# Selective state-space scan block followed by a mixture-of-experts feed-forward layer

A Trainium2 kernel in raw Bass, and a series of changes to it. Each change is traced through the code, then its result is given.

The kernel runs a software pipeline over sequences: each `beat` scans sequence b, runs the expert layer of sequence b - 1 and prepares sequence b + 1, in 72 positions that PE, VectorE and ScalarE each walk in their own instruction stream. PE shows each drive (step `pos + FIRST`) and row of C in PSUM, VectorE scans a drive against the decays and multiplies by C, GpSimd adds the terms into `y_acc`, and ScalarE makes decays, GELUs and the copies between preparation stages. The ten preparation stages pass through the shared PSUM tile `misc` and the shared SBUF tile `rest`, and the tuples `PREP_AT` and `prep_at` set the position at which each engine runs its share. The sync queue writes bf16 parts of B to DRAM, spreads them by quarters into two `b_spread` buffers, and loads `u_rows` and `c_parts`. Semaphore counts that grow by a fixed amount per sequence order all of this, so a wait placed ahead of work that its own poster needs would stop the machine.

## The inputs

The reference program's inputs, by name, type and shape:

~~~text
L0_attn_x: float32 [8, 512, 128]
L0_attn_norm_w: float32 [128]
L0_attn_x_proj_w: float32 [136, 128]
L0_attn_dt_proj_w: float32 [128, 8]
L0_attn_dt_proj_b: float32 [128]
L0_attn_A_log: float32 [128, 64]
L0_attn_D: float32 [128]
L0_attn_out_proj_w: float32 [128, 128]
L0_ffn_w_gate: float32 [8, 128]
L0_ffn_W1: float32 [8, 128, 512]
L0_ffn_b1: float32 [8, 512]
L0_ffn_W2: float32 [8, 512, 128]
L0_ffn_b2: float32 [8, 128]
~~~

## The kernel

This version passes the check below. Parts that the changes do not touch are left out, as marked.

~~~python
from collections import namedtuple
from contextlib import ExitStack
import concourse.bass as bass
from concourse import mybir
ALU = mybir.AluOpType
ACT = mybir.ActivationFunctionType
AXIS_X = mybir.AxisListType.X
F32 = mybir.dt.float32
BF16 = mybir.dt.bfloat16
P = 128
DIM = 128
STATE = 64
CHUNK = 64
TOK = 512
TILES = TOK // P
CHUNKS = TOK // CHUNK
DT_RANK = 8
EXPERTS = 8
HID = 512
KT = HID // P
C_GROUP = 32
C_GROUPS = STATE // C_GROUP
PARTS = 3
GROUP = 8
GROUPS = STATE // GROUP
QUARTER = 16
QUARTERS = STATE // QUARTER
BLOCK = 16
BLOCKS = TOK // BLOCK
PAIRS = P // BLOCK
PLANES = 4
GELU_RING = 4
LN_EPS = 1e-5
RMS_EPS = 1e-6
STEPS = STATE + GROUP
FIRST = GROUP
EXPERT_AT = [4, 12, 21, 29, 37, 46, 54, 62]
UP_AT = (0, 1, 3, 4)
DOWN_AT = (5, 6, 7, 8)
ADD_AT = 8
Moments = namedtuple("Moments", "stats mean_sum mean_gap squares mean gap_part within var var_eps rstd")
def wait_for(eng, sem, count):
    if isinstance(count, int) and count <= 0:
        return
    eng.wait_ge(sem, count)
def sandwich_kernel(nc, x, norm_w, x_proj_wT, dt_proj_wT, dt_proj_b, A_log, D, out_proj_wT,
                    w_gateT, W1, b1, W2, b2, ident_in, earlier_in, out):
    B = x.shape[0]
    x_dram = x.rearrange("b (j p) d -> b p j d", p=P)
    out_dram = out.rearrange("b (j p) d -> b p j d", p=P)
    b_planes = [nc.dram_tensor(f"b_planes{i}", [PLANES, QUARTERS, BLOCK, BLOCKS * QUARTER], BF16, kind="Internal").ap()
                for i in range(2)]
    with ExitStack() as ctx:
        def sb(name, shape, dt=F32):
            return ctx.enter_context(nc.sbuf_tensor(name, shape, dt))
        def bank(name):
            return ctx.enter_context(nc.psum_tensor(name, [P, TOK], F32))
        def sem(name):
            return ctx.enter_context(nc.semaphore(name))
# ... lines 60 to 80 left out
        def moments(name):
            return Moments(*[sb(f"{name}_{part}", [P, TILES, 6] if part == "stats" else [P, TILES])
                             for part in Moments._fields])
        row_moments = moments("row")
        ffn_moments_of = moments("ffn")
        rms_t = sb("rms_t", [P, TILES])
        rms_v = sb("rms_v", [P, TILES])
# ... lines 88 to 118 left out
        c_parts = [[sb(f"c_parts{i}_{g}", [PARTS * C_GROUP, TOK], BF16) for g in range(C_GROUPS)] for i in range(2)]
        b_part = [sb(f"b_part{s}", [P, QUARTERS, TILES, QUARTER], BF16) for s in range(PARTS)]
        u_part = [sb(f"u_part{s}", [P, TILES, DIM], BF16) for s in range(PARTS)]
        u_rows = sb("u_rows", [P, BLOCKS, DIM], BF16)
# ... lines 123 to 136 left out
        misc_tok = misc[:, :].rearrange("p (j d) -> p j d", j=TILES)
        misc_b = misc[:, 0:TILES * STATE].rearrange("p (j g n) -> p j g n", j=TILES, g=QUARTERS)
        rest_b = rest[:, 0:TILES * STATE].rearrange("p (j g n) -> p j g n", j=TILES, g=QUARTERS)
        rest_tok = rest[:, :].rearrange("p (j d) -> p j d", j=TILES)
        misc_gate = misc[:, 0:TILES * EXPERTS].rearrange("p (j e) -> p j e", j=TILES)
# ... lines 142 to 177 left out
        b_stored = sem("b_stored")
        u_turned = sem("u_turned")
        u_hi_ready = sem("u_hi_ready")
        u_rest_ready = sem("u_rest_ready")
        u_mid_ready = sem("u_mid_ready")
        u_lo_ready = sem("u_lo_ready")
        u_rows_in = sem("u_rows_in")
        spread_in = [sem(f"spread_in{i}") for i in range(2)]
# ... lines 186 to 245 left out
        def beats(eng, start, beat):
            start(0, 0)
            beat(0, 0, 0, ffn=False)
            with eng.Fori(1, B // 2) as i:
                beat(2 * i - 1, i - 1, 1)
                beat(2 * i, i, 0)
            beat(B - 1, B // 2 - 1, 1, more=False)
            beat(B, B // 2, 0, scan=False, more=False)
        WEIGHTS = 13
        U_LOADS = 7
        SPREAD_LOADS = BLOCK
        @block.sync
        def _(sp):
# ... lines 259 to 262 left out
            sp.dma_start(w_norm[:, :], norm_w.rearrange("(p a) -> p a", a=1)).then_inc(weights_in, 16)
            sp.dma_start(w_xproj[:, :], x_proj_wT).then_inc(weights_in, 16)
            sp.dma_start(w_dt[:, :], dt_proj_wT).then_inc(weights_in, 16)
            sp.dma_start(b_dt[:, :], dt_proj_b.rearrange("(p a) -> p a", a=1)).then_inc(weights_in, 16)
            sp.dma_start(a_log[:, :], A_log).then_inc(weights_in, 16)
            sp.dma_start(d_skip[:, :], D.rearrange("(p a) -> p a", a=1)).then_inc(weights_in, 16)
            sp.dma_start(w_out[:, :], out_proj_wT).then_inc(weights_in, 16)
            sp.dma_start(w_gate[:, :], w_gateT).then_inc(weights_in, 16)
            sp.dma_start(earlier[:, :, :], earlier_in).then_inc(weights_in, 16)
            sp.dma_start(x_in[1][:, :, :], x_dram[1]).then_inc(x_loaded[1], 16)
            def spread(g, par, k, only=range(BLOCK)):
                for t in only:
                    planes = b_planes[par][:, k, t, :].rearrange("(a s) x -> a s x", a=1).to_broadcast([2, PLANES, BLOCKS * QUARTER])
                    sp.dma_start(b_spread[k % 2][t:P:BLOCK, t, :, :].rearrange("s q n -> s (q n)"),
                                 planes).then_inc(spread_in[k % 2], 16)
            def c_parts_of(g, par):
                sp.wait_ge(c_lo_ready, g + 1)
                for n in range(C_GROUPS):
                    for s, part in enumerate((c_hi, c_mid, c_lo)):
                        sp.dma_start(c_parts[par][n][C_GROUP * s:C_GROUP * (s + 1), :],
                                     part[C_GROUP * n:C_GROUP * (n + 1), :]).then_inc(c_parts_in, 16)
            def b_planes_of(g, par):
                sp.wait_ge(b_lo_ready, g + 1)
                for plane, s in enumerate((0, 1, 2, 0)):
                    for k in range(QUARTERS):
                        sp.dma_start(b_planes[par][plane, k].rearrange("t (w x) -> (t w) x", w=CHUNKS),
                                     b_part[s][:, k, :, :].rearrange("p j n -> p (j n)")).then_inc(b_stored, 16)
            def u_rows_of(g):
                for pair, s in enumerate((0, 0, 0, 2, 1, 1, 1)):
                    sp.dma_start(u_rows[BLOCK * pair:BLOCK * (pair + 1), :, :].rearrange("t (w j) d -> t w (j d)", w=CHUNKS),
                                 u_part[s][:, :, :].rearrange("p j d -> p (j d)")).then_inc(u_rows_in, 16)
            c_parts_of(0, 0)
            b_planes_of(0, 0)
            sp.wait_ge(spread_zeroed, 1)
            sp.wait_ge(b_stored, 16 * PLANES * QUARTERS)
            spread(0, 0, 0)
            sp.wait_ge(u_lo_ready, 1)
            u_rows_of(0)
            spread(0, 0, 1)
            sp.dma_start(w_up[:, :, :], W1.rearrange("e p h -> p e h")).then_inc(ffn_in, 16)
            sp.dma_start(b_up[:, :, :], b1).then_inc(ffn_in, 16)
            for e in range(EXPERTS):
                sp.dma_start(w_down[:, e, :, :], W2[e].rearrange("(k p) d -> p k d", p=P)).then_inc(ffn_in, 16)
            sp.dma_start(b_down[:, :], b2).then_inc(ffn_in, 16)
            def start(b, par):
                pass
            def beat(b, half, par, ffn=True, scan=True, more=True):
                if ffn and more:
                    nxt = b + 1 if isinstance(b, int) else sp.snap(b + 1)
                    sp.wait_ge(mid_sum, b)
                    sp.dma_start(x_in[1 - par][:, :, :], x_dram[bass.ds(nxt, 1)].rearrange("a p j d -> (a p) j d")
                                 ).then_inc(x_loaded[1 - par], 16)
                if scan:
                    for k in range(2, QUARTERS):
                        sp.wait_ge(drive_shown, b * STATE + (k - 1) * QUARTER)
                        spread(b, par, k)
                if more:
                    c_parts_of(b + 1, 1 - par)
                    b_planes_of(b + 1, 1 - par)
                    sp.wait_ge(b_stored, 16 * PLANES * QUARTERS * (b + 2))
                    sp.wait_ge(u_lo_ready, b + 2)
                    spread(b + 1, 1 - par, 0)
                    sp.wait_ge(drive_shown, (b + 1) * STATE)
                    u_rows_of(b + 1)
                    spread(b + 1, 1 - par, 1, range(BLOCK if isinstance(b, int) and b == 0 else BLOCK - 1))
                if ffn:
                    done = b - 1 if isinstance(b, int) else sp.snap(b - 1)
                    sp.wait_ge(out_ready, b)
                    sp.dma_start(out_dram[bass.ds(done, 1)].rearrange("a p j d -> (a p) j d"), out_tile[:, :, :]
                                 ).then_inc(out_stored, 16)
                    sp.wait_ge(out_stored, 16 * b)
                if more and ffn:
                    spread(b + 1, 1 - par, 1, range(BLOCK - 1, BLOCK))
            beats(sp, start, beat)
        FFN_LOADS = 3 + EXPERTS
        PREP_AT = (5, 9, 25, 28, 34, 37, 44, 47, 53, 56)
        @block.gpsimd
        def _(pool):
            nc.gpsimd.memset(rms_eps[:, :], RMS_EPS)
            nc.gpsimd.memset(minus_half[:, :], -0.5).then_inc(half_set, 1)
            pool.wait_ge(half_set, 1)
            def power(m, var_sem, rstd_sem, count):
                pool.wait_ge(var_sem, count)
                nc.gpsimd.tensor_tensor(m.rstd[:, :], m.var_eps[:, :], minus_half[:, :], ALU.pow).then_inc(rstd_sem, 1)
            def prep_rstd(g):
                m = row_moments
                power(m, in_var, in_rstd, g + 1)
                pool.wait_ge(in_rstd, g + 1)
                nc.gpsimd.tensor_tensor(rms_t[:, :], m.rstd[:, :], m.rstd[:, :], ALU.mult).then_inc(in_rstd2, 1)
                pool.wait_ge(in_rstd2, g + 1)
                nc.gpsimd.tensor_tensor(rms_v[:, :], rms_t[:, :], m.var[:, :], ALU.mult).then_inc(in_rstd2v, 1)
                pool.wait_ge(in_rstd2v, g + 1)
                nc.gpsimd.tensor_tensor(rms_e[:, :], rms_v[:, :], rms_eps[:, :], ALU.add).then_inc(in_rms_e, 1)
                pool.wait_ge(in_rms_e, g + 1)
                nc.gpsimd.tensor_tensor(rms[:, :], rms_e[:, :], minus_half[:, :], ALU.pow).then_inc(in_rms, 1)
                pool.wait_ge(in_rms, g + 1)
                nc.gpsimd.tensor_tensor(rstd_rms[:, :], rms[:, :], m.rstd[:, :], ALU.mult).then_inc(in_scales, 1)
            prep_rstd(0)
            def start(b, par):
                pass
            def beat(b, half, par, ffn=True, scan=True, more=True):
                if scan:
                    pool.wait_ge(skip_ready, b + 1)
                    for n in range(STATE):
                        done = b * STATE + n
                        pool.wait_ge(term_ready, done + 1)
                        wait_for(pool, term_added, done)
                        nc.gpsimd.tensor_tensor(y_acc[par][:, :], y_acc[par][:, :], term[n % 4][:, :],
                                                ALU.add).then_inc(term_added, 1)
                        if more and n == PREP_AT[0] + 1:
                            prep_rstd(b + 1)
                    power(row_moments, attn_var, attn_rstd, b + 1)
                    power(row_moments, mid_var, mid_rstd, b + 1)
                if ffn:
                    power(ffn_moments_of, ffn_var, ffn_rstd, b)
            beats(pool, start, beat)
        @block.scalar
        def _(act):
            act.wait_ge(weights_in, 16 * WEIGHTS)
            nc.scalar.activation(a_exp[:, :], a_log[:, :], ACT.Exp).then_inc(a_exp_done, 1)
            act.wait_ge(a_exp_done, 1)
            nc.scalar.mul(a_neg[:, :], a_exp[:, :], -1.0).then_inc(a_ready, 1)
            def prep(g, par, at):
                if at == 0:
                    act.wait_ge(zn_turned, g + 1)
                    wait_for(act, drive_input_ready, g)
                    nc.scalar.activation(xnT[:, :], misc[:, :], ACT.Copy, scale=w_norm[:, :])
                    nc.scalar.activation(xn_blocks[:, :].rearrange("p (j t w) -> p w j t", j=TILES, t=BLOCK),
                                         misc[:, :].rearrange("p (w j t) -> p w j t", w=CHUNKS, j=TILES),
                                         ACT.Copy, scale=w_norm[:, :]).then_inc(xn_ready, 1)
                if at == 1:
                    act.wait_ge(z_turned, g + 1)
                    wait_for(act, attn_ready, g - 1)
                    nc.scalar.activation(y_acc[par][:, :], misc[:, :], ACT.Copy, scale=d_skip[:, :]).then_inc(skip_ready, 1)
                if at == 2:
                    act.wait_ge(c_ready, g + 1)
                    wait_for(act, c_parts_in, 16 * PARTS * C_GROUPS * g)
                    nc.scalar.copy(c_hi[:, :], misc[0:STATE, :]).then_inc(c_hi_ready, 1)
                if at == 3:
                    act.wait_ge(c_rest_ready, g + 1)
                    nc.scalar.copy(c_mid[:, :], rest[0:STATE, :]).then_inc(c_mid_ready, 1)
                if at == 4:
                    act.wait_ge(b_ready, g + 1)
                    wait_for(act, b_stored, 16 * PLANES * QUARTERS * g)
                    nc.scalar.copy(b_part[0][:, :, :, :].rearrange("p g j n -> p j g n"), misc_b).then_inc(b_hi_ready, 1)
                if at == 5:
                    act.wait_ge(b_rest_ready, g + 1)
                    nc.scalar.copy(b_part[1][:, :, :, :].rearrange("p g j n -> p j g n"), rest_b).then_inc(b_mid_ready, 1)
                if at == 6:
                    act.wait_ge(low_ready, g + 1)
                    nc.scalar.copy(low, misc[0:DT_RANK, :]).then_inc(low_copied, 1)
                if at == 8:
                    act.wait_ge(u_turned, g + 1)
                    wait_for(act, u_rows_in, 16 * U_LOADS * g)
                    nc.scalar.copy(u_part[0][:, :, :], misc_tok).then_inc(u_hi_ready, 1)
                if at == 9:
                    act.wait_ge(u_rest_ready, g + 1)
                    nc.scalar.copy(u_part[1][:, :, :], rest_tok).then_inc(u_mid_ready, 1)
                if at == 7:
                    act.wait_ge(soft_split, g + 1)
                    nc.scalar.activation(soft_abs[:, :], misc[:, :], ACT.Abs, bias=b_dt[:, :]).then_inc(abs_ready, 1)
                    act.wait_ge(abs_ready, g + 1)
                    nc.scalar.activation(soft_abs[:, :], soft_abs[:, :], ACT.Exp, scale=-1.0).then_inc(soft_exp_ready, 1)
                    act.wait_ge(soft_exp_ready, g + 1)
                    nc.scalar.activation(soft_abs[:, :], soft_abs[:, :], ACT.Ln, bias=1.0).then_inc(soft_ready, 1)
            for at in range(10):
                prep(0, 0, at)
            def decays(r, par, g, first, last):
                for n in range(GROUP * g + first, GROUP * g + last):
                    out = decay[g % 2][:, :].rearrange("p (c n t) -> p c n t", n=GROUP, t=CHUNK)
                    nc.scalar.activation(out[:, :, n % GROUP, 1:CHUNK],
                                         delta[par][:, :].rearrange("p (c t) -> p c t", t=CHUNK)[:, :, 1:CHUNK],
                                         ACT.Exp, scale=a_neg[:, n:n + 1]).then_inc(decay_ready, 1)
            def start(b, par):
                act.wait_ge(delta_ready, b + 1)
                act.wait_ge(decay_zeroed, 1)
                decays(b, par, 0, 0, GROUP)
                decays(b, par, 1, 0, GROUP)
            prep_at = (16, 19, 24, 27, 33, 35, 41, 45, 51, 54)
            decays_at = (0, 8, 16, 24, 32, 40, 49, 57)
            def beat(b, half, par, ffn=True, scan=True, more=True):
                f = b - 1
                def gelu(e, k):
                    unit = f * EXPERTS * KT + e * KT + k
                    act.wait_ge(h_shown, unit + 1)
                    if e > 0:
                        act.wait_ge(y_added, unit + 1 - GELU_RING)
                    nc.scalar.activation(hidden[k % GELU_RING][:, :], h_bank[k % 2][:, :], ACT.Gelu,
                                         bias=b_up[:, e, k:k + 1]).then_inc(hidden_ready, 1)
                if ffn:
                    act.wait_ge(ffn_in, 16 * FFN_LOADS)
                for pos in range(STEPS):
                    for j, at in enumerate(decays_at):
                        first = 2 * (pos - at)
                        if first not in range(0, GROUP, 2):
                            continue
                        if j + 2 < GROUPS and scan:
                            g = j + 2
                            if first == 0:
                                act.wait_ge(scanned, b * STATE + GROUP * (g - 1))
                            decays(b, par, g, first, first + 2)
                        elif j + 2 >= GROUPS and more:
                            g = j + 2 - GROUPS
                            if first == 0 and g == 0:
                                act.wait_ge(delta_ready, b + 2)
                            if first == 0:
                                act.wait_ge(scanned, (b + 1) * STATE + GROUP * (g - 1))
                            decays(b + 1, 1 - par, g, first, first + 2)
                    if ffn and pos == 1:
                        act.wait_ge(z2_turned, f + 1)
                        nc.scalar.copy(z2T[:, :], misc[:, :]).then_inc(z2T_ready, 1)
                    if ffn and pos == 3:
                        act.wait_ge(gate_l_ready, f + 1)
                        nc.scalar.activation(gate_e[:, :, :], gate_l[:, :, :], ACT.Exp).then_inc(gate_e_ready, 1)
                    if more and pos in prep_at:
                        prep(b + 1, 1 - par, prep_at.index(pos))
                    if ffn and pos in EXPERT_AT:
                        for k in range(KT):
                            gelu(EXPERT_AT.index(pos), k)
                    if ffn and pos == 8:
                        act.wait_ge(combine_turned, f + 1)
                        nc.scalar.copy(combineT, misc[0:EXPERTS, :]).then_inc(combineT_ready, 1)
                    if ffn and pos == 10:
                        act.wait_ge(bias_shown, f + 1)
                        nc.scalar.copy(ffn_acc[:, :, :], misc_tok).then_inc(ffn_acc_set, 1)
            beats(act, start, beat)
        @block.tensor
        def _(pe):
            pe.wait_ge(weights_in, 16 * WEIGHTS)
            pe.wait_ge(select_built, 1)
            def block_tokens(tile, j):
                return tile[:, j * P:(j + 1) * P]
            def prep(g, at, after_post):
# ... lines 496 to 513 left out
                if at == 3:
                    pe.wait_ge(c_hi_ready, g + 1)
                    pe.wait_ge(c_rest_ready, g + 1)
                    for j in range(TILES):
                        last = nc.tensor.matmul(misc_b[:, j, :, :], block_tokens(xn_blocks, j), w_xproj[:, DT_RANK:DT_RANK + STATE],
                                                start=True, stop=True)
                    last.then_inc(b_ready, 1)
                if at == 4:
                    pe.wait_ge(b_hi_ready, g + 1)
                    pe.wait_ge(b_rest_ready, g + 1)
                    nc.tensor.matmul(misc[0:DT_RANK, :], w_xproj[:, 0:DT_RANK], xnT[:, :], start=True, stop=True).then_inc(low_ready, 1)
                if at == 5:
                    pe.wait_ge(low_copied, g + 1)
                    nc.tensor.matmul(misc[:, :], w_dt[:, :], low, start=True, stop=True).then_inc(dt_ready, 1)
                if at == 6:
                    pe.wait_ge(drive_input_ready, g + 1)
                    pe.wait_ge(soft_split, g + 1)
                    pe.wait_ge(abs_ready, g + 1)
                    for j in range(TILES):
                        last = nc.tensor.transpose(misc[:, j * P:(j + 1) * P], block_tokens(delta_x, j), ident[:, :])
                    last.then_inc(u_turned, 1)
            for at in range(7):
                prep(0, at, False)
            def show_drive(r, step):
                g, w = step // GROUP, step % CHUNKS
                k, first = GROUP * g // QUARTER, GROUP * g % QUARTER
                if w == 0 and first == 0:
                    pe.wait_ge(spread_in[k % 2], 16 * SPREAD_LOADS * (2 * r + k // 2 + 1))
                wait_for(pe, scanned, r * STATE + step - 1)
                bank_view = drive[step % 2][:, :].rearrange("p (n j t) -> p j n t", n=GROUP, j=TILES)
                for j in range(TILES):
                    q = TILES * w + j
                    last = nc.tensor.matmul(bank_view[:, j, :, :], u_rows[:, q, :],
                                            b_spread[k % 2][:, :, q, first:first + GROUP].rearrange("p t n -> p n t"),
                                            start=True, stop=True)
                last.then_inc(drive_shown, 1)
            def show_c(r, par, n):
                wait_for(pe, term_ready, r * STATE + n - 1)
                nc.tensor.matmul(c_rows[n % 2][:, :],
                                 select[:, n % C_GROUP:n % C_GROUP + 1].to_broadcast([PARTS * C_GROUP, P]),
                                 c_parts[par][n // C_GROUP][:, :], start=True, stop=True).then_inc(c_shown, 1)
            def states(r, par, step):
                if step == 0:
                    pe.wait_ge(c_parts_in, 16 * PARTS * C_GROUPS * (r + 1))
                    pe.wait_ge(u_rows_in, 16 * U_LOADS * (r + 1))
                if step < STATE:
                    show_drive(r, step)
                if step >= GROUP:
                    show_c(r, par, step - GROUP)
            def start(b, par):
                for step in range(FIRST):
                    states(b, par, step)
            prep_at = (14, 18, 22, 30, 38, 43, 50)
            def beat(b, half, par, ffn=True, scan=True, more=True):
                f = b - 1
                def up(e, k):
                    unit = f * EXPERTS * KT + e * KT + k
                    if e > 0 or k >= 2:
                        pe.wait_ge(hidden_ready, unit - 1)
                    nc.tensor.matmul(h_bank[k % 2][:, :], w_up[:, e, k * P:(k + 1) * P], z2T[:, :],
                                     start=True, stop=True).then_inc(h_shown, 1)
                def down(e, k):
                    unit = f * EXPERTS * KT + e * KT + k
                    pe.wait_ge(hidden_ready, unit + 1)
                    if k == 0 and e > 0:
                        pe.wait_ge(expert_added, f * EXPERTS + e)
                    for j in range(TILES):
                        last = nc.tensor.matmul(y_tok[:, j, :], hidden[k % GELU_RING][:, j * P:(j + 1) * P],
                                                w_down[:, e, k, :], start=(k == 0 and j == 0), stop=(k == KT - 1),
                                                skip_group_check=True)
                    last.then_inc(y_added, 1)
                for pos in range(STEPS):
                    if ffn and pos == 1:
                        pe.wait_ge(z2_ready, f + 1)
                        pe.wait_ge(attn_normed, f + 1)
                        for j in range(TILES):
                            last = nc.tensor.transpose(misc[:, j * P:(j + 1) * P], z2_tok[:, j, :], ident[:, :])
                        last.then_inc(z2_turned, 1)
                    if ffn and pos == 3:
                        pe.wait_ge(z2T_ready, f + 1)
                        for j in range(TILES):
                            last = nc.tensor.matmul(misc_gate[:, j, :], z2T[:, j * P:(j + 1) * P], w_gate[:, :],
                                                    start=True, stop=True)
                        last.then_inc(gate_shown, 1)
                    if ffn and pos == 8:
                        pe.wait_ge(combine_ready, f + 1)
                        pe.wait_ge(gate_l_ready, f + 1)
                        for j in range(TILES):
                            last = nc.tensor.transpose(misc[0:EXPERTS, j * P:(j + 1) * P], combine[:, j, :], ident[:, :])
                        last.then_inc(combine_turned, 1)
                    if ffn and pos == 11:
                        pe.wait_ge(combineT_ready, f + 1)
                        for j in range(TILES):
                            last = nc.tensor.matmul(misc_tok[:, j, :], combineT[:, j * P:(j + 1) * P], b_down[:, :],
                                                    start=True, stop=True)
                        last.then_inc(bias_shown, 1)
                    if scan and pos == 67:
                        pe.wait_ge(term_added, (b + 1) * STATE)
                        pe.wait_ge(u_hi_ready, b + (2 if more else 1))
                        pe.wait_ge(u_rest_ready, b + (2 if more else 1))
                        for j in range(TILES):
                            last = nc.tensor.matmul(misc_tok[:, j, :], y_acc[par][:, j * P:(j + 1) * P],
                                                    w_out[:, :], start=True, stop=True)
                        last.then_inc(attn_ready, 1)
                    if more and pos in prep_at:
                        prep(b + 1, prep_at.index(pos), ffn)
                    if ffn:
                        for e, at in enumerate(EXPERT_AT):
                            if pos - at in DOWN_AT:
                                down(e, DOWN_AT.index(pos - at))
                            if pos == at == EXPERT_AT[0]:
                                pe.wait_ge(ffn_in, 16 * FFN_LOADS)
                            if pos - at in UP_AT:
                                up(e, UP_AT.index(pos - at))
                    if scan and pos + FIRST < STEPS:
                        states(b, par, pos + FIRST)
                    if more and pos + FIRST >= STEPS:
                        states(b + 1, 1 - par, pos + FIRST - STEPS)
            beats(pe, start, beat)
        @block.vector
        def _(dve):
            for i in range(2):
                last = nc.vector.memset(decay[i][:, :], 0.0)
            last.then_inc(decay_zeroed, 1)
            for i in range(2):
                last = nc.vector.memset(b_spread[i][:, :, :, :].rearrange("p t q n -> p (t q n)").bitcast(F32), 0.0)
            last = nc.vector.memset(u_rows[96:P, :, :].rearrange("p q d -> p (q d)").bitcast(F32), 0.0)
            last.then_inc(spread_zeroed, 1)
            def token_stats(m, src, stats_sem, halves_sem, moments_sem, var_sem, count):
                for j in range(TILES):
                    last = nc.vector.bn_stats(m.stats[:, j, :], src[:, j, :])
                last.then_inc(stats_sem, 1)
                dve.wait_ge(stats_sem, count)
                nc.vector.tensor_tensor(m.mean_sum[:, :], m.stats[:, :, 1], m.stats[:, :, 4], ALU.add)
                nc.vector.tensor_tensor(m.mean_gap[:, :], m.stats[:, :, 1], m.stats[:, :, 4], ALU.subtract)
                nc.vector.tensor_tensor(m.squares[:, :], m.stats[:, :, 2], m.stats[:, :, 5], ALU.add).then_inc(halves_sem, 1)
                dve.wait_ge(halves_sem, count)
                nc.vector.tensor_scalar(m.mean[:, :], m.mean_sum[:, :], 0.5, None, ALU.mult)
                nc.vector.scalar_tensor_tensor(out=m.gap_part[:, :], in0=m.mean_gap[:, :], scalar=0.25, in1=m.mean_gap[:, :],
                                               op0=ALU.mult, op1=ALU.mult)
                nc.vector.tensor_scalar(m.within[:, :], m.squares[:, :], 1.0 / DIM, None, ALU.mult).then_inc(moments_sem, 1)
                dve.wait_ge(moments_sem, count)
                nc.vector.tensor_tensor(m.var[:, :], m.within[:, :], m.gap_part[:, :], ALU.add)
                nc.vector.scalar_tensor_tensor(out=m.var_eps[:, :], in0=m.within[:, :], scalar=LN_EPS, in1=m.gap_part[:, :],
                                               op0=ALU.add, op1=ALU.add).then_inc(var_sem, 1)
            def normalise(m, dst, src, scale):
                for j in range(TILES):
                    last = nc.vector.tensor_scalar(dst[:, j, :], src[:, j, :], m.mean[:, j:j + 1], scale[:, j:j + 1],
                                                   ALU.subtract, ALU.mult)
                return last
            def prep(g, half_g, par, at):
# ... lines 665 to 672 left out
                if at == 2:
                    dve.wait_ge(c_hi_ready, g + 1)
                    wait_for(dve, u_lo_ready, g)
                    nc.vector.tensor_tensor(rest[0:STATE, :], misc[0:STATE, :], c_hi[:, :], ALU.subtract).then_inc(c_rest_ready, 1)
                if at == 3:
# ... lines 678 to 705 left out
                if at == 9:
                    dve.wait_ge(u_mid_ready, g + 1)
                    nc.vector.tensor_tensor(u_part[2][:, :, :], rest_tok, u_part[1][:, :, :],
                                            ALU.subtract).then_inc(u_lo_ready, 1)
            prep(0, 0, 0, 0)
            dve.wait_ge(weights_in, 16 * WEIGHTS)
# ... lines 712 to 715 left out
            def state_of(r, step):
                g, w = step // GROUP, step % CHUNKS
                if w == 0:
                    dve.wait_ge(decay_ready, r * STATE + GROUP * (g + 1))
                    wait_for(dve, term_ready, r * STATE + GROUP * (g - 1))
                dve.wait_ge(drive_shown, r * STATE + step + 1)
                part = bass.ts(w, GROUP * CHUNK)
                nc.vector.tensor_tensor_scan(state[g % 2][:, part], decay[g % 2][:, part], drive[step % 2][:, :],
                                             0.0, ALU.mult, ALU.add).then_inc(scanned, 1)
            def term_of(r, n):
                done = r * STATE + n
                g = n // GROUP
                dve.wait_ge(c_shown, done + 1)
                if n % GROUP == 0:
                    dve.wait_ge(scanned, r * STATE + GROUP * (g + 1))
                wait_for(dve, term_added, done - 3)
                states = state[g % 2][:, :].rearrange("p (c n t) -> p c n t", n=GROUP, t=CHUNK)
                nc.vector.tensor_tensor(term[n % 4][:, :].rearrange("p (c t) -> p c t", t=CHUNK),
                                        states[:, :, n % GROUP, :],
                                        c_rows[n % 2][:, :].rearrange("p (c t) -> p c t", t=CHUNK),
                                        ALU.mult).then_inc(term_ready, 1)
            def start(b, par):
                for step in range(FIRST):
                    state_of(b, step)
            def beat(b, half, par, ffn=True, scan=True, more=True):
                f = b - 1
                def close(at):
# ... lines 743 to 796 left out
                def add_expert(e):
                    dve.wait_ge(y_added, f * EXPERTS * KT + (e + 1) * KT)
                    dve.wait_ge(ffn_acc_set, f + 1)
                    if e > 0:
                        dve.wait_ge(expert_added, f * EXPERTS + e)
                    for j in range(TILES):
                        last = nc.vector.scalar_tensor_tensor(out=ffn_acc[:, j, :], in0=y_tok[:, j, :],
                                                              scalar=combine[:, j, e:e + 1], in1=ffn_acc[:, j, :],
                                                              op0=ALU.mult, op1=ALU.add)
                    last.then_inc(expert_added, 1)
                def finish(at):
# ... lines 808 to 811 left out
                    if at == 1:
                        dve.wait_ge(ffn_rstd, f + 1)
                        normalise(m, ffn_ln, ffn_acc, m.rstd).then_inc(ffn_normed, 1)
                        dve.wait_ge(ffn_normed, f + 1)
                        if not more:
                            dve.wait_ge(out_stored, 16 * f)
                        nc.vector.tensor_tensor(out_tile[:, :, :], ffn_ln[:, :, :], x_mid[1 - par][:, :, :],
                                                ALU.add).then_inc(out_ready, 1)
                for pos in range(STEPS):
                    step = pos + FIRST
                    if scan and step < STEPS:
                        if step % GROUP == 0:
                            term_of(b, step - GROUP)
                        if step < STATE:
                            state_of(b, step)
                        if step % GROUP > 0:
                            term_of(b, step - GROUP)
                    if more and step >= STEPS:
                        state_of(b + 1, step - STEPS)
                    if scan and pos in (67, 69, 71):
                        close((67, 69, 71).index(pos))
                    if ffn and pos in (2, 4):
                        gate((2, 4).index(pos))
                    if more and pos in PREP_AT:
                        prep(b + 1, half + par, 1 - par, PREP_AT.index(pos))
                    if ffn and pos - ADD_AT in EXPERT_AT:
                        add_expert(EXPERT_AT.index(pos - ADD_AT))
                    if ffn and pos in (70, 71):
                        finish((70, 71).index(pos))
            beats(dve, start, beat)
_INS = ['L0_attn_x', 'L0_attn_norm_w', 'x_proj_wT', 'dt_proj_wT', 'L0_attn_dt_proj_b', 'L0_attn_A_log', 'L0_attn_D',
        'out_proj_wT', 'w_gateT', 'L0_ffn_W1', 'b1_cols', 'L0_ffn_W2', 'L0_ffn_b2', 'ident', 'earlier']
def kernel(**inputs):
# ... lines 845 to 858 left out
    for name in _INS:
        arrays[f"in_{name}"] = laid[name]
        args.append(nc.dram_tensor(f"in_{name}", laid[name].shape, mybir.dt.from_np(laid[name].dtype),
                                   kind="ExternalInput").ap())
    shape = laid['L0_attn_x'].shape
    out = nc.dram_tensor("out_0", shape, F32, kind="ExternalOutput").ap()
# ... lines 865 to 868 left out
~~~

## The check

Each version is built for the chip and then run in the instruction-level simulator with its race detector on. The run must end, and the outputs must be finite and agree with the reference within bounds. A version can fail by a data race (a PSUM bank conflict among them), a semaphore race, a deadlock, NaN or inf, wrong values, a read of memory that it has not written, or a refusal by the build. The simulator fills memory that was never written with NaN and refuses most reads of bytes that still belong to an earlier tile.

## Change 1, to the kernel above

~~~diff
--- before.py
+++ after.py
@@ -335,7 +335,7 @@
                     spread(b + 1, 1 - par, 1, range(BLOCK - 1, BLOCK))
             beats(sp, start, beat)
         FFN_LOADS = 3 + EXPERTS
-        PREP_AT = (5, 9, 25, 28, 34, 37, 44, 47, 53, 56)
+        PREP_AT = (5, 9, 25, 28, 34, 37, 43, 47, 52, 55)
         @block.gpsimd
         def _(pool):
             nc.gpsimd.memset(rms_eps[:, :], RMS_EPS)
@@ -438,7 +438,7 @@
                 act.wait_ge(decay_zeroed, 1)
                 decays(b, par, 0, 0, GROUP)
                 decays(b, par, 1, 0, GROUP)
-            prep_at = (16, 19, 24, 27, 33, 35, 41, 45, 51, 54)
+            prep_at = (16, 19, 24, 27, 33, 35, 41, 44, 50, 53)
             decays_at = (0, 8, 16, 24, 32, 40, 49, 57)
             def beat(b, half, par, ffn=True, scan=True, more=True):
                 f = b - 1
@@ -563,7 +563,7 @@
             def start(b, par):
                 for step in range(FIRST):
                     states(b, par, step)
-            prep_at = (14, 18, 22, 30, 38, 43, 50)
+            prep_at = (14, 16, 22, 30, 38, 41, 48)
             def beat(b, half, par, ffn=True, scan=True, more=True):
                 f = b - 1
                 def up(e, k):
~~~

The change moves several prep stages for the next sequence one or two positions earlier in the vector, scalar and tensor loops. Two things are to be checked: whether ScalarE can post `low_copied` without an `h_shown` that PE issues only after its prep stage at position 41, and whether PE's prep stage at position 16 can get `misc` released without an `up` still behind it.

PE's stage 5 now stands at position 41 and opens with `pe.wait_ge(low_copied, g + 1)`. ScalarE posts that in its stage 6, also at position 41, behind the `gelu` calls of expert 4 at position 37. `gelu(4, 3)` needs `h_shown` from `up(4, 3)`, which `UP_AT` puts at 37 + 4 = 41, and in PE's loop body `prep` precedes `up`. Each side waits for the other.

PE's stage at position 16 is stage 1, whose product ScalarE reads from `misc` after `z_turned`. Until then `misc` holds stage 0's product, which ScalarE's two stage 0 activations read at its position 16; the second posts `xn_ready`. Ahead of them, at position 12, `gelu(1, 3)` needs in beat 1 `h_shown` at 8, and PE has posted 7. The eighth is `up(1, 3)` at 12 + 4 = 16, behind PE's stage 1.

So PE holds for `xn_ready` 3 and ScalarE for `h_shown` 8. Beat 0 runs without `ffn`; beat 1 meets position 16 before 41, and the machine deadlocks there.

Verdict: it deadlocks.

Result: the version deadlocked.

~~~text
DeadlockException: Deadlock detected!
simulate(): machine quiescent with 13 timeline(s) still parked — deadlock:
  Core 0: PE waits for ACT, ACT waits for PE.
  The program has branches, so an instruction said to be still to come may never run.
  Core 0: PE is stuck at I-3510 (Matmult, kernel.py:508): xn_ready (Sem122) is 2 and must be >= 3. ACT I-1917 (Activation, kernel.py:390) would add 1, but comes 9 instructions after I-1905, where ACT is stuck; 1 more instruction would add to it.
  Core 0: ACT is stuck at I-1905 (EventSemaphore, just before kernel.py:450): h_shown (Sem192) is 7 and must be >= 8. PE I-3317 (Matmult, kernel.py:573) adds 1 on each pass of its loop, and PE is stuck in that loop at I-3510; 127 more instructions would add to it.
[cut]
~~~

## Change 2, to the kernel above

This one passes the check and is taken as given; some later changes start from it.

~~~diff
--- before.py
+++ after.py
@@ -312,17 +312,19 @@
                     sp.wait_ge(mid_sum, b)
                     sp.dma_start(x_in[1 - par][:, :, :], x_dram[bass.ds(nxt, 1)].rearrange("a p j d -> (a p) j d")
                                  ).then_inc(x_loaded[1 - par], 16)
-                if scan:
-                    for k in range(2, QUARTERS):
+                for k in range(2, QUARTERS):
+                    if scan:
                         sp.wait_ge(drive_shown, b * STATE + (k - 1) * QUARTER)
                         spread(b, par, k)
+                    if more and k == 2:
+                        c_parts_of(b + 1, 1 - par)
                 if more:
-                    c_parts_of(b + 1, 1 - par)
                     b_planes_of(b + 1, 1 - par)
                     sp.wait_ge(b_stored, 16 * PLANES * QUARTERS * (b + 2))
-                    sp.wait_ge(u_lo_ready, b + 2)
+                    sp.wait_ge(u_turned, b + 2)
                     spread(b + 1, 1 - par, 0)
                     sp.wait_ge(drive_shown, (b + 1) * STATE)
+                    sp.wait_ge(u_lo_ready, b + 2)
                     u_rows_of(b + 1)
                     spread(b + 1, 1 - par, 1, range(BLOCK if isinstance(b, int) and b == 0 else BLOCK - 1))
                 if ffn:
@@ -335,7 +337,7 @@
                     spread(b + 1, 1 - par, 1, range(BLOCK - 1, BLOCK))
             beats(sp, start, beat)
         FFN_LOADS = 3 + EXPERTS
-        PREP_AT = (5, 9, 25, 28, 34, 37, 44, 47, 53, 56)
+        PREP_AT = (5, 9, 20, 22, 27, 30, 32, 36, 43, 46)
         @block.gpsimd
         def _(pool):
             nc.gpsimd.memset(rms_eps[:, :], RMS_EPS)
@@ -438,7 +440,7 @@
                 act.wait_ge(decay_zeroed, 1)
                 decays(b, par, 0, 0, GROUP)
                 decays(b, par, 1, 0, GROUP)
-            prep_at = (16, 19, 24, 27, 33, 35, 41, 45, 51, 54)
+            prep_at = (12, 17, 19, 21, 26, 28, 29, 34, 41, 44)
             decays_at = (0, 8, 16, 24, 32, 40, 49, 57)
             def beat(b, half, par, ffn=True, scan=True, more=True):
                 f = b - 1
@@ -563,7 +565,7 @@
             def start(b, par):
                 for step in range(FIRST):
                     states(b, par, step)
-            prep_at = (14, 18, 22, 30, 38, 43, 50)
+            prep_at = (13, 15, 19, 23, 29, 32, 40)
             def beat(b, half, par, ffn=True, scan=True, more=True):
                 f = b - 1
                 def up(e, k):
@@ -601,7 +603,7 @@
                         for j in range(TILES):
                             last = nc.tensor.transpose(misc[0:EXPERTS, j * P:(j + 1) * P], combine[:, j, :], ident[:, :])
                         last.then_inc(combine_turned, 1)
-                    if ffn and pos == 11:
+                    if ffn and pos == 10:
                         pe.wait_ge(combineT_ready, f + 1)
                         for j in range(TILES):
                             last = nc.tensor.matmul(misc_tok[:, j, :], combineT[:, j * P:(j + 1) * P], b_down[:, :],
~~~

## Change 3, on top of change 2

~~~diff
--- before.py
+++ after.py
@@ -312,19 +312,17 @@
                     sp.wait_ge(mid_sum, b)
                     sp.dma_start(x_in[1 - par][:, :, :], x_dram[bass.ds(nxt, 1)].rearrange("a p j d -> (a p) j d")
                                  ).then_inc(x_loaded[1 - par], 16)
-                for k in range(2, QUARTERS):
-                    if scan:
+                if scan:
+                    for k in range(2, QUARTERS):
                         sp.wait_ge(drive_shown, b * STATE + (k - 1) * QUARTER)
                         spread(b, par, k)
-                    if more and k == 2:
-                        c_parts_of(b + 1, 1 - par)
                 if more:
+                    c_parts_of(b + 1, 1 - par)
                     b_planes_of(b + 1, 1 - par)
                     sp.wait_ge(b_stored, 16 * PLANES * QUARTERS * (b + 2))
-                    sp.wait_ge(u_turned, b + 2)
+                    sp.wait_ge(u_lo_ready, b + 2)
                     spread(b + 1, 1 - par, 0)
                     sp.wait_ge(drive_shown, (b + 1) * STATE)
-                    sp.wait_ge(u_lo_ready, b + 2)
                     u_rows_of(b + 1)
                     spread(b + 1, 1 - par, 1, range(BLOCK if isinstance(b, int) and b == 0 else BLOCK - 1))
                 if ffn:
~~~

The change restores the sync queue's earlier order, with `c_parts_of` after both spreads and `u_lo_ready` ahead of the next spread, and keeps the earlier prep positions. Two things are to be checked: whether `u_lo_ready` at vector position 46 implies that quarter 2's reads of `b_spread[0]` are finished, and whether the earlier prep stages need only `c_parts_in`, `b_stored` and `u_rows_in` counts already reachable.

`sp.wait_ge(u_lo_ready, b + 2)` now stands before `spread(b + 1, 1 - par, 0)`, the writer of `b_spread[0]`. Vector stage 9 posts it at position 46, after that position's `state_of`, step 54, has waited for `drive_shown` at b * 64 + 55. Quarter 2 is steps 32 to 47. Each step increments `drive_shown` on the last of its four matmuls, and the Trainium skill's page "TensorE: Matmul & The Clock Gate" says that matmuls complete in program order, so 55 increments cover all of quarter 2.

For sequence b + 1, ScalarE waits for `c_parts_in` at 96 * (b + 1), `b_stored` at 256 * (b + 1) and `u_rows_in` at 112 * (b + 1), at positions 19, 26 and 41. These count the loads of sequences 0 to b. PE's step 0 of sequence b already waited for the first and third count. The sync queue waited for the second before `spread` of quarter 0 of sequence b, which that same step needed. All three are met before beat b's position 0, whatever order the queue takes in beat b.

Verdict: it passes the check.

Result: the version passed the check.

## Change 4, to the kernel above

~~~diff
--- before.py
+++ after.py
@@ -335,7 +335,7 @@
                     spread(b + 1, 1 - par, 1, range(BLOCK - 1, BLOCK))
             beats(sp, start, beat)
         FFN_LOADS = 3 + EXPERTS
-        PREP_AT = (5, 9, 25, 28, 34, 37, 44, 47, 53, 56)
+        PREP_AT = (5, 9, 25, 28, 34, 37, 43, 47, 52, 55)
         @block.gpsimd
         def _(pool):
             nc.gpsimd.memset(rms_eps[:, :], RMS_EPS)
@@ -438,7 +438,7 @@
                 act.wait_ge(decay_zeroed, 1)
                 decays(b, par, 0, 0, GROUP)
                 decays(b, par, 1, 0, GROUP)
-            prep_at = (16, 19, 24, 27, 33, 35, 41, 45, 51, 54)
+            prep_at = (16, 19, 24, 27, 33, 35, 41, 44, 50, 53)
             decays_at = (0, 8, 16, 24, 32, 40, 49, 57)
             def beat(b, half, par, ffn=True, scan=True, more=True):
                 f = b - 1
~~~

The change moves three vector prep stages and three scalar prep stages one position earlier and leaves the tensor schedule as it was. Two things are to be checked: whether PE can post `dt_ready` at position 43 without a scan that the vector engine issues after its own position 43, and whether `u_hi_ready`, `u_rest_ready` and `u_mid_ready` can still be posted in turn without a circular wait.

PE's stage 5 at position 43 waits on `low_copied`, from ScalarE's stage 6 at 41. That stage lies behind the decay wait at 40, 48 scans, the last from vector position 39, and behind `gelu(4, 3)` at 37, answered by `up(4, 3)` at PE position 41. PE reaches 43 after showing step 50 at 42, which needs 49 scans, the last from vector position 40. `dt_ready` therefore asks for no scan past position 40, and the vector's stage 6 may stand at 43.

ScalarE's stage 7 at 44 posts `abs_ready` before the `gelu` calls at 46, whose `gelu(5, 3)` needs `up(5, 3)` at PE position 50, behind PE's stage 6. That stage finds `abs_ready` posted and the vector's stages 6 and 7 at 43 and 47, posts `u_turned`, and `up(5, 3)` frees ScalarE. The decay wait at 49 needs 56 scans, vector position 47. Stage 8 at 50 posts `u_hi_ready`; vector stage 8 stands at 52; ScalarE's stage 9 at 53 posts `u_mid_ready` ahead of the `gelu` calls at 54; the vector takes it at 55. No link points forward.

Verdict: it passes the check.

Result: the version passed the check.

## Change 5, to the kernel above

~~~diff
--- before.py
+++ after.py
@@ -312,17 +312,19 @@
                     sp.wait_ge(mid_sum, b)
                     sp.dma_start(x_in[1 - par][:, :, :], x_dram[bass.ds(nxt, 1)].rearrange("a p j d -> (a p) j d")
                                  ).then_inc(x_loaded[1 - par], 16)
-                if scan:
-                    for k in range(2, QUARTERS):
+                for k in range(2, QUARTERS):
+                    if scan:
                         sp.wait_ge(drive_shown, b * STATE + (k - 1) * QUARTER)
                         spread(b, par, k)
+                    if more and k == 2:
+                        c_parts_of(b + 1, 1 - par)
                 if more:
-                    c_parts_of(b + 1, 1 - par)
                     b_planes_of(b + 1, 1 - par)
                     sp.wait_ge(b_stored, 16 * PLANES * QUARTERS * (b + 2))
-                    sp.wait_ge(u_lo_ready, b + 2)
+                    sp.wait_ge(u_turned, b + 2)
                     spread(b + 1, 1 - par, 0)
                     sp.wait_ge(drive_shown, (b + 1) * STATE)
+                    sp.wait_ge(u_lo_ready, b + 2)
                     u_rows_of(b + 1)
                     spread(b + 1, 1 - par, 1, range(BLOCK if isinstance(b, int) and b == 0 else BLOCK - 1))
                 if ffn:
~~~

The change issues `c_parts_of` between the two spreads on the sync queue and gates `spread(b + 1, 1 - par, 0)` on `u_turned`, with `u_lo_ready` awaited before `u_rows_of`. Two things are to be checked: whether `c_lo_ready` can be posted without the quarter 3 spread queued behind it, and whether `u_turned` implies that quarter 2's reads of `b_spread[0]` have finished.

`c_parts_of(b + 1, 1 - par)` opens with `sp.wait_ge(c_lo_ready, g + 1)`, and the quarter 3 spread is queued behind it. Quarter 3 is steps 48 to 63; PE first waits on its `spread_in[1]` count at step 48, position 40. ScalarE posts `c_mid_ready` in stage 3 at 27, behind `gelu(2, 3)`, which needs PE position 25, and the decay wait at 24, which needs vector position 23. The vector's stage 3 follows at 28, where `state_of` takes step 36. That is a drive of quarter 2, whose spread was issued before `c_parts_of`. The queue moves on twelve positions ahead of quarter 3's first reader.

`spread(b + 1, 1 - par, 0)` overwrites `b_spread[0]`, last read by step 47, which PE issues at position 39. `u_turned` hangs on the last transpose of PE's stage 6 at position 50. Matmuls complete in program order, as the Trainium skill's page "TensorE: Matmul & The Clock Gate" states, so `u_turned` at b + 2 follows those reads. `u_rows_of` still comes after all 64 drives and `u_lo_ready`.

Verdict: it passes the check.

Result: the version passed the check.

## Change 6, on top of change 2

~~~diff
--- before.py
+++ after.py
@@ -603,7 +603,7 @@
                         for j in range(TILES):
                             last = nc.tensor.transpose(misc[0:EXPERTS, j * P:(j + 1) * P], combine[:, j, :], ident[:, :])
                         last.then_inc(combine_turned, 1)
-                    if ffn and pos == 10:
+                    if ffn and pos == 11:
                         pe.wait_ge(combineT_ready, f + 1)
                         for j in range(TILES):
                             last = nc.tensor.matmul(misc_tok[:, j, :], combineT[:, j * P:(j + 1) * P], b_down[:, :],
~~~

The change moves the tensor engine's bias matmul into `misc_tok` from position 10 to position 11. Two things are to be checked: whether ScalarE's wait on `bias_shown` at position 10 can be met without work that ScalarE issues later, and whether the copy into `ffn_acc` reads `misc` before PE's prep stage at position 13 overwrites it.

ScalarE's copy at position 10 waits on `bias_shown`, which PE now posts at position 11, after `pe.wait_ge(combineT_ready, f + 1)`, a post of ScalarE's position 8. The bias matmul newly stands behind the rest of PE's position 10: `down(0, 1)`, the drive of step 18 and `show_c` of row 10. `down(0, 1)` needs `hidden_ready` at f * 32 + 2, from `gelu(0, 1)` at ScalarE position 4. The drive needs 17 scans; the 17th, at vector position 8, needs decay group 2, which ScalarE issues at positions 0 to 3. `show_c` needs nine terms, the ninth also at vector position 8. Nothing is asked of ScalarE past its position 8.

The copy reads `misc_tok` after `bias_shown` and posts `ffn_acc_set`. PE's stage 0 stays at 13 with the call `prep(b + 1, prep_at.index(pos), ffn)`, and 11 still precedes 13. The instructions exchanged write `y_tok`, `drive` and `c_rows`, not `misc`. The order between copy and stage 0 rests on counts that the diff leaves as in the version it starts from, and the copy needs PE only through 11.

Verdict: it passes the check.

Result: the version passed the check.

## Change 7, on top of change 5

~~~diff
--- before.py
+++ after.py
@@ -337,7 +337,7 @@
                     spread(b + 1, 1 - par, 1, range(BLOCK - 1, BLOCK))
             beats(sp, start, beat)
         FFN_LOADS = 3 + EXPERTS
-        PREP_AT = (5, 9, 25, 28, 34, 37, 44, 47, 53, 56)
+        PREP_AT = (5, 9, 20, 22, 27, 30, 32, 36, 43, 46)
         @block.gpsimd
         def _(pool):
             nc.gpsimd.memset(rms_eps[:, :], RMS_EPS)
~~~

The change moves eight of the vector engine's ten prep stages to earlier positions and leaves the scalar and tensor prep positions as they were. Two things are to be checked: whether `u_mid_ready` can be posted without a scan that the vector engine issues after position 46, and whether `c_hi_ready` can be posted without one that it issues after position 20.

Vector stage 9, now at position 46, opens with `dve.wait_ge(u_mid_ready, g + 1)`. ScalarE posts that in stage 9 at 54, behind position 49, where `decays_at` opens the next sequence's group 0 with `act.wait_ge(scanned, (b + 1) * STATE + GROUP * (g - 1))`, that is 56 scans of the present sequence. Through position 46 the vector engine has issued steps 0 to 54, 55 scans; the 56th belongs to position 47. That is a circle.

Vector stage 2, now at position 20, waits on `c_hi_ready`. ScalarE posts it in stage 2 at position 24, and in its loop body the decays come before `prep`: position 24 opens group 5 and waits for 32 scans. Vector position 20 issues step 28 ahead of its stage, which makes 29 scans; steps 29 to 31 belong to positions 21 to 23.

In beat 0, which prepares sequence 1, the vector engine holds for `c_hi_ready` at 2 and ScalarE for `scanned` at 32 with 29 posted. Position 20 precedes 46 in the same stream, so this circle is met first and the kernel deadlocks.

Verdict: it deadlocks.

Result: the version deadlocked.

~~~text
DeadlockException: Deadlock detected!
simulate(): machine quiescent with 17 timeline(s) still parked — deadlock:
  Core 0: ACT waits for DVE, DVE waits for ACT.
  The program has branches, so an instruction said to be still to come may never run.
  Core 0: ACT is stuck at I-1758 (Activation, kernel.py:435): scanned (Sem157) is 29 and must be >= 32. DVE I-6367 (TensorScalarPtr, kernel.py:725) would add 1, but comes 2 instructions after I-6364, where DVE is stuck; 226 more instructions would add to it.
  Core 0: DVE is stuck at I-6364 (EventSemaphore, just before kernel.py:678): c_hi_ready (Sem126) is 1 and must be >= 2. ACT I-1762 (TensorCopy, kernel.py:402) would add 1, but comes 3 instructions after I-1758, where ACT i
~~~
